# A change to a kernel

A Trainium2 kernel in raw Bass. Each change is traced through the code before it is run; then its result is given, and at the end why.

## The inputs

From the reference program:

~~~python
kernel_name = 'mk_hybrid_d1_jaxref_r4_37da21'
~~~

The reference program's inputs, by name, type and shape:

~~~text
L0_attn_a_x: float32 [2, 2048, 256]
L0_attn_a_Wqkv: float32 [256, 192]
L0_attn_a_Wout: float32 [64, 256]
L0_attn_a_bout: float32 [256]
L0_attn_b_Wq: float32 [256, 256]
L0_attn_b_bq: float32 [256]
L0_attn_b_Wk: float32 [256, 256]
L0_attn_b_bk: float32 [256]
L0_attn_b_Wv: float32 [256, 256]
L0_attn_b_bv: float32 [256]
L0_attn_b_Wo: float32 [256, 256]
L0_attn_b_bo: float32 [256]
L0_ffn_ln_gamma: float32 [256]
L0_ffn_ln_beta: float32 [256]
L0_ffn_abel_w: float32 [256, 256]
L0_ffn_abel_b: float32 [256]
L0_ffn_moe_gate_w: float32 [256, 8]
L0_ffn_moe_gate_b: float32 [8]
L0_ffn_ew1: float32 [8, 256, 512]
L0_ffn_eb1: float32 [8, 512]
L0_ffn_ew2: float32 [8, 512, 256]
L0_ffn_eb2: float32 [8, 256]
L0_ffn_gens: float32 [3, 256, 256]
L0_ffn_gc_w: float32 [512, 1]
L0_ffn_gc_b: float32 [1]
~~~

## The kernel

This version passes the check below. Parts that the changes do not touch are left out, as marked.

~~~python
from contextlib import ExitStack
import concourse.bass as bass
from concourse import mybir
F32, F32R, BF16, I32 = mybir.dt.float32, mybir.dt.float32r, mybir.dt.bfloat16, mybir.dt.int32
ACT, ALU, AX = mybir.ActivationFunctionType, mybir.AluOpType, mybir.AxisListType
P = 128
EPS = 1e-5
BANK = 512
LOWEST = -3.0e38
def build(nc, d, out):
    B, N, C = d["L0_attn_a_x"].shape
    HD = d["L0_attn_a_Wout"].shape[0]
    E, _, H = d["L0_ffn_ew1"].shape
# ... lines 14 to 16 left out
    T = B * N
    NT = T // P
    BT = N // P
    KC = C // P
    HC = H // P
# ... lines 22 to 31 stand in the diff
    with ctx:
        def sb(name, shape, dt=F32):
            return ctx.enter_context(nc.sbuf_tensor(name, shape, dt))
        taken = []
        def sem(name):
            taken.append(nc.alloc_semaphore(name))
            return taken[-1]
# ... lines 39 to 46 left out
        xs = sb("xs", [P, NT, C])
        rows = under("rows", [P, 2, 2, (KC + HC) * P], F32)
        queries = under("queries", [P, 3, 2, KC, BANK], F32)
        xh = sb("xh", [P, NT, CW])
        keys = under("keys", [P, BT // GT, 2, KC, BANK], F32)
        low2_in = under("low2_in", [P, E, HC, C], F32)
        ab = sb("ab", [P, NT, C])
# ... lines 54 to 70 left out
        ident = sb("ident", [P, P])
# ... lines 72 to 74 left out
        onesb = sb("onesb", [P, P], BF16)
        onesf = sb("onesf", [1, P])
        mhalf = sb("mhalf", [P, 2 * GT])
        eidx = sb("eidx", [P, E])
# ... lines 79 to 86 stand in the diff
        shares = under("shares", [P, 2, 2, BANK], F32)
# ... lines 88 to 94 stand in the diff
        high2 = nc.dram_tensor("high2", (E, P, HC * C), F32).ap()
        xs_out = nc.dram_tensor("residual", (NG, P, GT * C), F32).ap()
        ab_out = nc.dram_tensor("dense", (NG, P, GT * C), F32).ap()
        x_in = sem("x_in")
        class Arena:
            def __init__(self, flat):
                self.flat, self.at = flat, 0
            def take(self, *shape, dt=F32, rows=P):
                n = 1
                for s in shape:
                    n *= s
                w = n if dt in (F32, I32) else (n + 1) // 2
                v = self.flat[0:rows, self.at:self.at + w]
                self.at += w
                assert self.at <= self.flat.shape[1], self.at
                if dt != F32:
                    v = v.bitcast(dt)
                if len(shape) == 2:
                    v = v.rearrange("p (a b) -> p a b", a=shape[0])
                if len(shape) == 3:
                    v = v.rearrange("p (a b c) -> p a b c", a=shape[0], b=shape[1])
                return v
        def flat(t):
            return t[:].rearrange("p a b -> p (a b)")
# ... lines 119 to 126 left out
        def psum(b, n=1):
            return bank[:, b:b + n, :].rearrange("p a b -> p (a b)")
        def copy(eng, o, i, scale=1.0):
            return eng.activation(o, i, ACT.Copy, scale=scale)
        def raised(eng, o, i):
            return eng.activation(o, i, ACT.Copy, bias=1.0)
        def weights():
# ... lines 134 to 159 left out
            thr = a2.take(24)
            cmp = a2.take(24)
            sf, scf, scale = a2.take(1), a2.take(1), a2.take(1)
# ... lines 163 to 172 stand in the diff
            g_mx, g_row, g_top, g_all, A_ok, AT_ps, AT_ok = sem("g_mx"), sem("g_row"), sem("g_top"), sem("g_all"), sem("A_ok"), sem("AT_ps"), sem("AT_ok")
            horner_ps, X_ok, s_ok = sem("horner_ps"), sem("X_ok"), sem("s_ok")
            A2_ps, A2_ok, A3_ps, A3_ok, A3T_ps, A3T_ok = (sem("A2_ps"), sem("A2_ok"), sem("A3_ps"), sem("A3_ok"),
                                                          sem("A3T_ps"), sem("A3T_ok"))
            poly_ok, b_ok = sem("poly_ok"), sem("b_ok")
# ... lines 178 to 186 left out
            with nc.Block() as block:
                @block.sync
                def _(sp):
# ... lines 190 to 218 left out
                    for c in range(KC):
                        sp.dma_start(ew1[:, c, :, :], d["L0_ffn_ew1"][:, c * P:(c + 1) * P, :].rearrange("e p h -> p e h")
                                     ).then_inc(w_ew, 16)
# ... lines 222 to 230 stand in the diff
                    def then(ins):
                        nonlocal n
                        n += 1
                        ins.then_inc(order, 1)
                        pool.wait_ge(order, n)
                    def select(t, pattern, base, cm, op, fill):
                        return pool.affine_select(out=t, in_=t, compare_op=op, fill=fill, base=base, pattern=pattern,
                                                  channel_multiplier=cm)
                    pool.iota(ki, pattern=[[1, 24]], base=127, channel_multiplier=0).then_inc(iotas, 1)
# ... lines 240 to 247 stand in the diff
                    pool.memset(onesf[:], 1.0).then_inc(consts, 1)
                    then(pool.memset(eye, 0.0))
# ... lines 250 to 257 stand in the diff
                    select(causal[:], [[-1, P]], 0, 1, ALU.is_ge, LOWEST).then_inc(consts, 1)
# ... lines 259 to 270 left out
                def _(v):
                    n = 0
                    def then(ins):
                        nonlocal n
                        n += 1
                        ins.then_inc(dve, 1)
                        v.wait_ge(dve, n)
                    def parts(o, src, width, rows):
                        r, q = rem[0:rows, 0:width], p2[0:rows, 0:width]
                        then(v.tensor_copy(o[0:rows, :], src))
                        then(v.tensor_tensor(r, src, o[0:rows, :], ALU.subtract))
                        then(v.tensor_copy(q, r))
# ... lines 283 to 294 stand in the diff
                                         apply_absolute_value=True))
# ... lines 296 to 329 left out
                    then(v.tensor_scalar(eb1s, eb1s, 1.0 / C, None, ALU.mult))
# ... lines 331 to 338 stand in the diff
# ... lines 339 to 486 left out
        def after(eng, semaphore, value):
            if not isinstance(value, int) or value >= 1:
                eng.wait_ge(semaphore, value)
        class Norm:
# ... lines 491 to 516 left out
            def roots(self, pool, n, many=1):
                u = n % self.ring
                at = slice(u * 2 * GT, (u + many) * 2 * GT)
                pool.wait_ge(self.arg_ok, 2 * (n + many))
                pool.tensor_tensor(self.roots_[:, at], self.args[:, at], mhalf[:, 0:1].to_broadcast([P, many * 2 * GT]), ALU.pow).then_inc(self.root_ok, 1)
        qT = work[0:HD + 1, 0:T]
        route = Arena(work[:, WORK - ROUTE:WORK])
# ... lines 524 to 534 stand in the diff
# ... lines 535 to 538 left out
            nb = [a.take(GT) for _ in range(2)]
            cm = [a.take(HD, rows=HD) for _ in range(B)]
            nrm = Norm("a", a)
# ... lines 542 to 597 left out
                    def normalise(g):
                        u = g % 2
                        nrm.statistics(v, g, xs[:, g * GT:(g + 1) * GT, :])
                        v.wait_ge(nrm.root_ok, g + 1)
                        v.scalar_tensor_tensor(nb[u], nrm.sum[u], -0.5, nrm.root[u][:, 0, :], ALU.mult, ALU.mult
                                               ).then_inc(nb_ok, 1)
                        v.wait_ge(nb_ok, g + 1)
                        after(v, lnT_ps, g - 1)
                        for t in range(GT):
                            v.tensor_scalar(ln[u][:, t, :], xs[:, g * GT + t, :], nrm.root[u][:, 0, t:t + 1],
                                            nb[u][:, t:t + 1], ALU.mult, ALU.add).then_inc(ln_ok, 1)
# ... lines 609 to 738 left out
        def mixture(r):
            a = Arena(work[:, T:WORK - ROUTE])
            bias = Arena(work[:, T:T + E * C]).take(E, C)
            xT = [a.take(KC, BANK) for _ in range(2)]
            nrm = Norm(f"f{r}", a, 4)
            nb = [a.take(2, GT) for _ in range(2)]
            c1 = [a.take(GT) for _ in range(2)]
            m1, m2, i1 = (a.take(GT) for _ in range(3))
            posf = a.take(2, GT)
# ... lines 748 to 753 stand in the diff
            rt = Arena(work[:, 0:T])
# ... lines 755 to 777 stand in the diff
            if r == 0:
# ... lines 779 to 798 stand in the diff
# ... lines 799 to 801 left out
            FIRST = 2 * RING - 1
            TURNS = (SLOTS - 1 - FIRST) // RING
            HALF = GT // 2
# ... lines 805 to 811 stand in the diff
                run([(j, j % RING, j // RING) for j in range(FIRST)])
                with eng.Fori(0, TURNS) as i:
                    run([(i * RING + k, k % RING, i + k // RING) for k in range(FIRST, FIRST + RING)])
                run([(j, j % RING, j // RING) for j in range(TAIL, SLOTS)])
            def is_last(j):
                return isinstance(j, int) and j == SLOTS - 1
            with nc.Block() as block:
                @block.vector
                def _(v):
                    n = 0
                    def then(ins):
                        nonlocal n
                        n += 1
                        ins.then_inc(dve, 1)
                        v.wait_ge(dve, n)
                    def statistics(g):
                        if r == 0:
                            v.wait_ge(att_ps, g + 1)
                            for h in range(2):
                                x2 = xs[:, g * GT + 2 * h:g * GT + 2 * h + 2, :].rearrange("p t c -> p (t c)")
# ... lines 832 to 838 stand in the diff
                        for k in range(2):
# ... lines 840 to 849 stand in the diff
# ... lines 850 to 853 left out
                    def choose(g):
                        found = lg[g % 2]
# ... lines 856 to 864 stand in the diff
                        v.tensor_tensor(dtop[:, tiles(g)], m2, m1, ALU.subtract).then_inc(d_ok, 1)
                        v.wait_ge(cnt_ok, g + 1)
                        csum = found[:, 0]
                        then(v.tensor_reduce(csum, cnt[g % 2].rearrange("p t e -> p e t"), AX.X, ALU.add))
                        v.tensor_tensor(run[(g + 1) % 2], run[g % 2], csum, ALU.add).then_inc(run_ok, 1)
                        v.wait_ge(run_ok, g + 1)
                    def locate(g):
                        v.wait_ge(rank_ps, g + 1)
                        pos = lg[g % 2]
                        v.tensor_tensor(pos, ranks,
                                        ebase[:].unsqueeze(1).to_broadcast([P, GT, E]), ALU.add).then_inc(pos_ok, 1)
# ... lines 876 to 884 stand in the diff
                                                   accum_out=zab[:, t:t + 1]).then_inc(zab_ok, 1)
# ... lines 886 to 913 stand in the diff
                    then(v.tensor_tensor_scan(tincl, ones[:, 0:E], ntile, 0.0, ALU.mult, ALU.add))
                    sx = cols(sidx[:], E - 1)
                    then(v.tensor_tensor(cmpt, sx, tincl[:, 0:E - 1].unsqueeze(1).to_broadcast([P, SLOTS, E - 1]), ALU.is_ge))
                    then(v.tensor_reduce(texpf, cmpt, AX.X, ALU.add))
                    v.tensor_copy(texp, texpf).then_inc(texp_ok, 1)
# ... lines 919 to 931 stand in the diff
# ... lines 932 to 934 left out
                    v.wait_ge(zab_ok, NT)
                    def copy_x(j, k, turn):
                        v.wait_ge(xhigh_ok, j + 1)
# ... lines 938 to 952 stand in the diff
                        v.wait_ge(dn_ps, j + 1)
                        after(v, y_st[k], 16 * turn)
                        v.tensor_tensor(yr[k][:, 0:C], bank[:, 6 + k % 2, 0:C], bias[:, bass.ds(e, 1), :], ALU.add).then_inc(y_ok, 1)
# ... lines 956 to 961 left out
                    def step(j, k, turn):
# ... lines 963 to 967 left out
                        v.tensor_tensor(f32r(q[:, 1]), bank[:, 4 + k % 2, :], q[:, 0], ALU.subtract).then_inc(hidT_ok, 1)
# ... lines 969 to 978 stand in the diff
                    gate_part(SLOTS - 1, SLOTS - 1)
# ... lines 980 to 1037 left out
                def _(pool):
                    for g in range(4):
                        nrm.roots(pool, g)
# ... lines 1041 to 1078 stand in the diff
                        if r == 1:
# ... lines 1080 to 1097 stand in the diff
                        else:
                            sp.wait_ge(dn_ps, SLOTS)
                        sp.wait_ge(spilled[g % 4], BACK + 16 * len(RETURNED) * (g // 4))
# ... lines 1101 to 1111 left out
                    if r == 1:
                        o = out.rearrange("b (n p) c -> p (b n) c", p=P)
                        for g in range(NG):
                            sp.wait_ge(x2_ok, 2 * (g + 1))
                            sp.dma_start(o[:, tiles(g), :], xs[:, tiles(g), :]).then_inc(o_st, 16)
# ... lines 1117 to 1127 stand in the diff
                                               bias=nb[g % 2][:, 0, t:t + 1]).then_inc(res_ok, 1)
                            act.wait_ge(lg_ps, g + 1)
# ... lines 1130 to 1138 stand in the diff
                    copy(act, bias.rearrange("p e c -> p (e c)"), psum(2, 4)).then_inc(bias_ok, 1)
                    def high_x(j, k):
                        act.wait_ge(xrT_ps, j + 1)
# ... lines 1142 to 1168 left out
                def _(pe):
# ... lines 1170 to 1176 left out
                    def turn(g):
                        pe.wait_ge(xh_ok, GT * (g + 1))
# ... lines 1179 to 1185 stand in the diff
                            last = pe.matmul(o, xT[g % 2][:, c, t * P:(t + 1) * P], abw[:, c, some], start=(c == 0), stop=(c == KC - 1))
                        return last
                    def route(g):
                        pe.wait_ge(xT_ok, g + 1)
                        after(pe, lg_ok, g)
# ... lines 1191 to 1200 stand in the diff
                        after(pe, run_ok, g)
                        after(pe, pos_ok, g)
                        o = ranks
                        pe.matmul(o, tri[:], cnt[g % 2], start=True, stop=False, skip_group_check=True)
                        pe.matmul(o, onesb[:], run[g % 2].unsqueeze(1).to_broadcast([P, GT, E]), start=False, stop=False,
                                  skip_group_check=True)
                        for t in range(GT - 1):
                            m = GT - 1 - t
# ... lines 1209 to 1214 stand in the diff
                        attend(2)
                    for g in range(NG + 1):
                        if g < NG:
                            turn(g)
# ... lines 1219 to 1225 stand in the diff
                            route(g)
# ... lines 1227 to 1241 stand in the diff
                        return pe.value_load(texp[0:1, j:j + 1] if isinstance(j, int) else texp[0:1, bass.ds(j, 1)],
                                             min_val=0, max_val=E - 1)
# ... lines 1244 to 1426 left out
                    def normalise(g):
                        u = g % 2
                        v.wait_ge(nrm.root_ok, g + 1)
                        v.scalar_tensor_tensor(nb, nrm.sum[u], -0.5, nrm.root[u][:, 0, :], ALU.mult, ALU.mult).then_inc(nb_ok, 1)
                        v.wait_ge(nb_ok, g + 1)
                        after(v, lnT_ps, KC * g)
                        for t in range(GT):
                            v.tensor_scalar(ln[:, t, :], xs[:, g * GT + t, :], nrm.root[u][:, 0, t:t + 1],
                                            nb[:, t:t + 1], ALU.mult, ALU.add).then_inc(ln_ok, 1)
# ... lines 1436 to 1752 left out
~~~

## The check

Each version is built for the chip and then run in the instruction-level simulator with its race detector on. The run must end, and the outputs must be finite and agree with the reference within bounds. A version can fail by a data race, a semaphore race, a deadlock, NaN or inf, wrong values, a read of memory that it has not written, or a refusal by the build. The simulator fills memory that was never written with NaN and refuses most reads of bytes that still belong to an earlier tile.

## Change 1, to the kernel above

~~~diff
--- before.py
+++ after.py
@@ -22,10 +22,11 @@
     GT = BANK // P
     NG = NT // GT
     SLOTS = 2 * T // P + E - 1
-    REGION = T + P
+    REGION = NT * P
+    XRING = 4
     CW = C + 2
     WORK = 7168
-    ROUTE = 669
+    ROUTE = 597
     QROW = 32
     DUMPS = 4
     ctx = ExitStack()
@@ -79,8 +80,9 @@
         ebase = sb("ebase", [P, E])
         steps = sb("steps", [P, NT])
         sidx = sb("sidx", [P, SLOTS])
-        zero = sb("zero", [P, CW])
-        token = sb("token", [P, NT])
+        grid = sb("grid", [P, E * NT], BF16)
+        pone = sb("pone", [P, 2])
+        dump = sb("dump", [P, SLOTS + 1])
         ctxm = sb("ctxm", [HD + 1, B, C])
         wout = sb("wout", [HD, C])
         hmask = sb("hmask", [HD, HD])
@@ -88,7 +90,7 @@
         whigh = under("whigh", [P, 6, BANK], F32)
         work = sb("work", [P, WORK])
         bank = ctx.enter_context(nc.psum_tensor("bank", [P, 8, BANK], F32))
-        xg = nc.dram_tensor("slots_in", (E * REGION + P, CW), F32).ap()
+        xn = nc.dram_tensor("normalised", (T, C), F32).ap()
         yg = nc.dram_tensor("results", (2 * T + 2 * P * DUMPS, CW), F32).ap()
         low1 = nc.dram_tensor("low1", (E, P, KC * H), F32).ap()
         low2 = nc.dram_tensor("low2", (E, P, HC * C), F32).ap()
@@ -163,10 +165,11 @@
             sqi = a2.take(1, dt=I32)
             ki = a2.take(24, dt=I32)
             ei, bi = a2.take(E, dt=I32), a2.take(E, dt=I32)
-            ti, ri, zi = a2.take(NT, dt=I32), a2.take(NT, dt=I32), a2.take(1, dt=I32)
+            ti, gi = a2.take(NT, dt=I32), a2.take(E * NT, dt=I32)
+            oi, di = a2.take(2, dt=I32), a2.take(SLOTS + 1, dt=I32)
             ji = a2.take(SLOTS, dt=I32)
+            assert (SLOTS + 1) % DUMPS == 0
             w_small, w_ew, w_gens, w_proj = sem("w_small"), sem("w_ew"), sem("w_gens"), sem("w_proj")
-            zero_ok, zeroed = sem("zero_ok"), sem("blank_tile")
             consts, iotas, order = sem("consts"), sem("iotas"), sem("pool_order")
             drift_ok, ew1_ps, ew1_ok, abw_ps, rows_ok = sem("drift"), sem("ew1_ps"), sem("ew1_centred"), sem("abw_ps"), sem("bias_rows")
             dve = sem("dve_order")
@@ -222,9 +225,8 @@
                     for c in range(HC):
                         sp.dma_start(ew2[:, c, :, :], d["L0_ffn_ew2"][:, c * P:(c + 1) * P, :].rearrange("e p h -> p e h")
                                      ).then_inc(w_ew, 16)
-                    sp.wait_ge(zero_ok, 2)
-                    sp.dma_start(xg[E * REGION:E * REGION + P, :], zero[:]).then_inc(zeroed, 16)
-                    sp.wait_ge(zeroed, 16)
+                    sp.wait_ge(w_small, 16 * 14)
+                    sp.wait_ge(w_ew, 16 * (KC + HC))
                 @block.gpsimd
                 def _(pool):
                     n = 0
@@ -240,8 +242,10 @@
                     pool.iota(ei, pattern=[[1, E]], base=-E, channel_multiplier=0).then_inc(iotas, 1)
                     pool.iota(bi, pattern=[[REGION, E]], base=0, channel_multiplier=0).then_inc(iotas, 1)
                     pool.iota(ti, pattern=[[P, NT]], base=0, channel_multiplier=0).then_inc(iotas, 1)
-                    pool.iota(ri, pattern=[[2 * P, NT]], base=0, channel_multiplier=2).then_inc(iotas, 1)
-                    pool.iota(zi, pattern=[[0, 1]], base=2 * T + 2 * P * (DUMPS - 1), channel_multiplier=2).then_inc(iotas, 1)
+                    pool.iota(gi, pattern=[[1, E * NT]], base=0, channel_multiplier=0).then_inc(iotas, 1)
+                    pool.iota(oi, pattern=[[P, 2]], base=1, channel_multiplier=1).then_inc(iotas, 1)
+                    pool.iota(di, pattern=[[0, (SLOTS + 1) // DUMPS], [2 * P, DUMPS]], base=2 * T + 2, channel_multiplier=2
+                              ).then_inc(iotas, 1)
                     pool.iota(ji, pattern=[[1, SLOTS]], base=0, channel_multiplier=0).then_inc(iotas, 1)
                     then(pool.memset(ident[:], 0.0))
                     select(ident[:], [[-1, P]], 0, 1, ALU.not_equal, 1.0).then_inc(consts, 1)
@@ -250,8 +254,6 @@
                     select(eye, [[P, KC], [-1, C]], 0, 1, ALU.not_equal, 1.0).then_inc(consts, 1)
                     then(pool.memset(identb[:], 0.0))
                     select(identb[:], [[-1, P]], 0, 1, ALU.not_equal, 1.0).then_inc(consts, 1)
-                    then(pool.memset(zero[:], 0.0))
-                    pool.memset(zero[:, C + 1:], -2.0 * P * DUMPS).then_inc(zero_ok, 1)
                     then(pool.memset(tri[:], 1.0))
                     select(tri[:], [[1, P]], 0, -1, ALU.is_gt, 0.0).then_inc(consts, 1)
                     then(pool.memset(causal[:], 0.0))
@@ -283,12 +285,14 @@
                         then(v.tensor_copy(o[QROW:QROW + rows, :], q))
                         then(v.tensor_tensor(r, r, q, ALU.subtract))
                         return v.tensor_copy(o[2 * QROW:2 * QROW + rows, :], r)
-                    v.wait_ge(iotas, 7)
+                    v.wait_ge(iotas, 8)
                     then(v.tensor_scalar(thr.bitcast(I32), ki, 23, None, ALU.logical_shift_left))
                     v.tensor_copy(eidx[:], ei)
                     v.tensor_copy(ebase[:], bi)
                     v.tensor_copy(steps[:], ti)
-                    v.tensor_copy(token[:], ri)
+                    v.tensor_copy(grid[:], gi)
+                    v.tensor_copy(pone[:], oi)
+                    v.tensor_copy(dump[:], di)
                     then(v.tensor_copy(sidx[:], ji))
                     v.wait_ge(w_gens, 16)
                     then(v.tensor_reduce(gsum, gens.rearrange("p m c j -> p (m c) j"), AX.X, ALU.add,
@@ -331,8 +335,6 @@
                     then(v.tensor_scalar(frow, frow, 1.0 / C, None, ALU.mult))
                     parts(eb1p, eb1s, H, E)
                     parts(abbp, frow, C + E, 1).then_inc(rows_ok, 1)
-                    v.wait_ge(zero_ok, 1)
-                    v.tensor_copy(zero[:, C:C + 1], zi).then_inc(zero_ok, 1)
                     for q, i in enumerate((2, 1, 0)):
                         v.wait_ge(b_ok, NROT * (q + 1))
                         for m in range(NROT):
@@ -524,11 +526,8 @@
         zab = route.take(NT)
         oh = route.take(2 * NT, E, dt=BF16).rearrange("p (k t) e -> p k t e", k=2)
         dtop, wts = route.take(NT), route.take(NT, 2)
-        slot = route.take(2, NT, dt=I32)
-        either = route.take(2 * SLOTS)
-        texp, trow = (either[:, q * SLOTS:(q + 1) * SLOTS].bitcast(I32) for q in range(2))
-        texpf = route.take(SLOTS)
-        tails = route.take(E, dt=I32)
+        texp = route.take(SLOTS, dt=I32)
+        takes, gives = route.take(SLOTS, dt=I32), route.take(SLOTS, dt=I32)
         def context():
             a = Arena(flat(ab))
             ln = [a.take(GT, C) for _ in range(2)]
@@ -748,6 +747,9 @@
             i2 = posf[:, 0]
             mine = a.take(2, GT, E)
             eq, cand = mine[:, 0], mine[:, 1]
+            whole_pos = a.take(2 * GT, dt=I32)
+            parts = a.take(2, 2 * GT, dt=I32)
+            lane = [a.take(2, 2 * GT) for _ in range(2)]
             cnt = [a.take(GT, E, dt=BF16) for _ in range(2)]
             run = [a.take(E, dt=BF16) for _ in range(2)]
             lg = [a.take(GT, E) for _ in range(2)]
@@ -755,23 +757,29 @@
             prod = rt.take(C, dt=BF16)
             ones, total = rt.take(NT), rt.take(E)
             done = rt.take(E, dt=I32)
-            ntile, tincl, ends = rt.take(E), rt.take(E), rt.take(E)
+            ntile, tincl = rt.take(E), rt.take(E)
+            tableT = rt.take(2, 2 * P, dt=BF16)
+            chosen = rt.take(2, SLOTS + 1, dt=BF16)
             cmpn, cmpt, weight = rt.take(E, NT), rt.take(SLOTS, E - 1), rt.take(SLOTS, E - 1)
-            tf, row, used = rt.take(SLOTS), rt.take(SLOTS), rt.take(SLOTS)
+            texpf, row, used = rt.take(SLOTS), rt.take(SLOTS), rt.take(SLOTS)
+            second, empty, source, target = (rt.take(SLOTS) for _ in range(4))
             z, gate, shut = ([rt.take(GT) for _ in range(2)] for _ in range(3))
             zz, gw2 = ([rt.take(GT, 2) for _ in range(2)] for _ in range(2))
             RING = 4
             x = Arena(flat(xh))
             x.take(2 * 2 * (KC + HC) * P)
-            xr = [x.take(CW) for _ in range(RING)]
+            xr = [x.take(C) for _ in range(RING)]
             xrT = [rows[:, u, :, 0:KC * P] for u in range(2)]
             hid = [x.take(H) for _ in range(2)]
             hidT = [rows[:, u, :, KC * P:] for u in range(2)]
             yr = [x.take(CW) for _ in range(RING)]
             junk = x.take(C)
-            back = [x.take(1, dt=I32) for _ in range(RING)]
-            spot = [x.take(1) for _ in range(RING)]
             assert RING == DUMPS
+            xa = Arena(flat(xh))
+            xhat = [xa.take(GT, C) for _ in range(XRING)]
+            lanes = [xa.take(2 * GT, 2 * P, dt=BF16) for _ in range(2)]
+            columns = [xa.take(2 * GT, E * NT, dt=BF16) for _ in range(2)]
+            assert E * NT == 2 * P
             cb = Arena(flat(xh))
             res = [cb.take(GT, 2 * CW).rearrange("p t (k c) -> p t k c", k=2) for _ in range(RING)]
             s = lambda name: sem(f"m{r}_" + name)
@@ -779,20 +787,23 @@
                 att_ps, x1_ok = s("att_ps"), s("x1")
             nb_ok, xh_ok, res_ok = s("nb"), s("xh"), s("res")
             xT_ps, xT_ok, ab_ps, gelu_ok, lg_ok = s("xT_ps"), s("xT"), s("dense_ps"), s("gelu"), s("logits")
-            dve, cnt_ok, rank_ps, pos_ok, slot_ok, rows_ok = (s("order"), s("cnt"), s("rank_ps"), s("pos"), s("slot"), s("rows"))
+            dve, cnt_ok, rank_ps, pos_ok, slot_ok = s("order"), s("cnt"), s("rank_ps"), s("pos"), s("slot")
+            hot_ok, tile_ok, table_ps, tableT_ok = s("hot"), s("tile"), s("table_ps"), s("tableT")
+            chosen_ok, found_ps, found_ok = s("chosen"), s("found_ps"), s("found")
             run_ok, d_ok, ed_ok, tot_ps = s("run"), s("d"), s("ed"), s("tot_ps")
             zab_ok = s("zab")
             lg_ps = s("logits_ps")
-            tails_ok, padded, texp_ok, scat = s("tails"), s("padded"), s("texp"), s("scattered")
+            texp_ok = s("texp")
             x_ld = [s(f"x_loaded{k}") for k in range(RING)]
             y_st = [s(f"y_scattered{k}") for k in range(RING)]
-            spot_ok, back_ok, zy_ok = s("spot"), s("back"), s("zy")
+            zy_ok = s("zy")
             xrT_ps, xhigh_ok, xrT_ok, up_ps, hid_ok = s("xrT_ps"), s("xhigh"), s("xrT"), s("up_ps"), s("hid")
             low_ld = s("weights_loaded")
             bias_ps, bias_ok = s("bias_ps"), s("bias")
             WEIGHTS = 48 if r == 1 else 32
             spilled = [s(f"spilled{k}") for k in range(4)]
-            BACK = 32 * NG // 4
+            SPILL = 48
+            BACK = SPILL * NG // 4
             RETURNED = ((xs, xs_out), (ab, ab_out)) if r == 1 else ((xs, xs_out),)
             hidT_ps, hhigh_ok, hidT_ok, dn_ps, y_ok = s("hidT_ps"), s("hhigh"), s("hidT"), s("down_ps"), s("y")
             y_ld = [s(f"results_loaded{k}") for k in range(RING)]
@@ -805,7 +816,11 @@
             assert GT == 4
             TAIL = FIRST + TURNS * RING
             ranks = bank[:, 7, 0:GT * E].rearrange("p (t e) -> p t e", t=GT)
-            logits = bank[:, 6, 0:GT * E].rearrange("p (t e) -> p t e", t=GT)
+            logits = bank[:, 5, 0:GT * E].rearrange("p (t e) -> p t e", t=GT)
+            totals = bank[:, 7, GT * E:GT * E + E]
+            found_at = bank[:, 7, 2 * P:4 * P].rearrange("p (q j) -> p q j", q=2)[:, :, 0:SLOTS]
+            table = bank[:, 6, :]
+            assert GT * E + E <= 2 * P and SLOTS <= P
             tiles = lambda g: slice(g * GT, (g + 1) * GT)
             def over_tiles(eng, step=None, run=None):
                 run = run or (lambda tiles: [step(*t) for t in tiles])
@@ -832,7 +847,7 @@
                                 v.tensor_tensor(x2, x2, bank[:, h, :], ALU.add).then_inc(x1_ok, 1)
                             v.wait_ge(x1_ok, 2 * (g + 1))
                         nrm.statistics(v, g, xs[:, tiles(g), :])
-                    def normalise(g):
+                    def factors(g):
                         u, q = g % 2, g % nrm.ring
                         v.wait_ge(nrm.root_ok, g + 1 if g < 4 else 3 + g // 2)
                         after(v, res_ok, GT * (g - 1))
@@ -840,10 +855,6 @@
                             v.scalar_tensor_tensor(nb[u][:, k, :], nrm.sum[q], -0.5, nrm.root[q][:, k, :], ALU.mult, ALU.mult
                                                    ).then_inc(nb_ok, 1)
                         v.tensor_scalar(c1[u], nrm.root[q][:, 0, :], 1.0, None, ALU.add).then_inc(nb_ok, 1)
-                        v.wait_ge(nb_ok, 3 * (g + 1))
-                        for t in range(GT):
-                            v.tensor_scalar(xh[:, g * GT + t, 0:C], xs[:, g * GT + t, :], nrm.root[q][:, 1, t:t + 1],
-                                            nb[u][:, 1, t:t + 1], ALU.mult, ALU.add).then_inc(xh_ok, 1)
                     eb = eidx[:].unsqueeze(1).to_broadcast([P, GT, E])
                     def best(src, m, i, onehot):
                         then(v.tensor_reduce(m, src, AX.X, ALU.max))
@@ -856,9 +867,6 @@
                         oh1, oh2 = oh[:, 0, tiles(g), :], oh[:, 1, tiles(g), :]
                         v.wait_ge(lg_ok, g + 1)
                         best(found, m1, i1, oh1)
-                        v.scalar_tensor_tensor(xh[:, tiles(g), C], token[:, tiles(g)], float(E), i1, ALU.subtract, ALU.subtract
-                                               ).then_inc(rows_ok, 1)
-                        v.tensor_scalar(xh[:, tiles(g), C + 1], i1, float(E), None, ALU.add).then_inc(rows_ok, 1)
                         then(v.scalar_tensor_tensor(found, oh1, LOWEST, found, ALU.mult, ALU.add))
                         best(found, m2, i2, oh2)
                         v.tensor_tensor(cnt[g % 2], oh1, oh2, ALU.add).then_inc(cnt_ok, 1)
@@ -876,9 +884,21 @@
                         v.wait_ge(pos_ok, g + 1)
                         then(v.tensor_tensor(mine, oh[:, :, tiles(g), :], pos.unsqueeze(1).to_broadcast([P, 2, GT, E]), ALU.mult))
                         then(v.tensor_reduce(posf, mine, AX.X, ALU.add))
-                        v.tensor_copy(slot[:, :, tiles(g)], posf).then_inc(slot_ok, 1)
+                        then(v.tensor_copy(whole_pos, posf.rearrange("p k t -> p (k t)")))
+                        v.tensor_scalar(parts[:, 0], whole_pos, P - 1, None, ALU.bitwise_and)
+                        then(v.tensor_scalar(parts[:, 1], whole_pos, P.bit_length() - 1, None, ALU.logical_shift_right))
+                        after(v, table_ps, g)
+                        v.tensor_copy(lane[g % 2], parts).then_inc(slot_ok, 1)
+                    def hot(g):
+                        u = g % 2
+                        v.wait_ge(slot_ok, g + 1)
+                        for i in range(2 * GT):
+                            v.tensor_scalar(lanes[u][:, i, 0:P], grid[:, 0:P], lane[u][:, 0, i:i + 1], pone[:, i // GT:i // GT + 1],
+                                            ALU.is_equal, ALU.mult).then_inc(hot_ok, 1)
+                            v.tensor_scalar(columns[u][:, i, :], grid[:], lane[u][:, 1, i:i + 1], None, ALU.is_equal
+                                            ).then_inc(hot_ok, 1)
                     def dense_gate(g):
-                        v.wait_ge(gelu_ok, g + 1)
+                        v.wait_ge(gelu_ok, 2 * (g + 1))
                         for t in range(g * GT, (g + 1) * GT):
                             after(v, zab_ok, t)
                             v.scalar_tensor_tensor(prod, ab[:, t, :], 1.0, gcw[:, 1, :], ALU.mult, ALU.mult,
@@ -886,28 +906,28 @@
                     LATE = {NG // 2: (0,), NG // 2 + 1: (1,), NG // 2 + 2: (2, 3)}
                     assert NG == 8
                     then(v.memset(run[0], 0.0))
+                    v.memset(lanes[1][:, 0:2, :], 0.0).then_inc(hot_ok, 1)
                     statistics(0)
                     statistics(1)
-                    normalise(0)
+                    factors(0)
                     statistics(2)
-                    normalise(1)
+                    factors(1)
                     statistics(3)
                     for g in range(NG):
                         choose(g)
                         if g == 0:
                             locate(g)
                         if g + 2 < NG:
-                            normalise(g + 2)
+                            factors(g + 2)
                         if g + 4 < NG:
                             statistics(g + 4)
                         if g >= 1:
                             locate(g)
+                        hot(g)
                         for h in LATE.get(g, ()):
                             dense_gate(h)
                     v.wait_ge(tot_ps, 1)
-                    then(v.tensor_copy(total, bank[:, 6, 0:E]))
-                    then(v.tensor_tensor(ends, total, ebase[:], ALU.add))
-                    v.tensor_copy(tails, ends).then_inc(tails_ok, 1)
+                    then(v.tensor_copy(total, totals))
                     then(v.memset(ones, 1.0))
                     then(v.tensor_tensor(cmpn, cols(total, NT), steps[:].unsqueeze(1).to_broadcast([P, E, NT]), ALU.is_gt))
                     then(v.tensor_reduce(ntile, cmpn, AX.X, ALU.add))
@@ -919,13 +939,22 @@
                     then(v.tensor_tensor(weight, cmpt, ntile[:, 0:E - 1].unsqueeze(1).to_broadcast([P, SLOTS, E - 1]), ALU.mult))
                     then(v.tensor_reduce(row, weight, AX.X, ALU.add))
                     then(v.tensor_tensor(row, sidx[:], row, ALU.subtract))
-                    then(v.tensor_scalar(tf, texpf, float(REGION), float(-E * REGION), ALU.mult, ALU.add))
-                    then(v.scalar_tensor_tensor(row, row, float(P), tf, ALU.mult, ALU.add))
+                    then(v.scalar_tensor_tensor(row, texpf, float(NT), row, ALU.mult, ALU.add))
                     then(v.tensor_scalar(used, sidx[:], tincl[:, E - 1:E], None, ALU.is_lt))
-                    then(v.tensor_tensor(row, row, used, ALU.mult))
-                    then(v.tensor_scalar(row, row, float(E * REGION), None, ALU.add))
-                    v.tensor_copy(trow, row).then_inc(texp_ok, 1)
+                    then(v.scalar_tensor_tensor(row, row, 1.0, used, ALU.add, ALU.mult))
+                    for c in range(2):
+                        v.tensor_scalar(chosen[:, c, 0:SLOTS], row, pone[:, c:c + 1], None, ALU.is_equal).then_inc(chosen_ok, 1)
                     v.tensor_scalar(done, tincl, 1.0, None, ALU.max).then_inc(texp_ok, 1)
+                    v.wait_ge(found_ps, 1)
+                    v.tensor_scalar(second, found_at[:, 0, :], P + 0.5, None, ALU.is_gt)
+                    v.tensor_scalar(empty, found_at[:, 0, :], 0.5, None, ALU.is_lt)
+                    then(v.tensor_copy(target, found_at[:, 0, :]))
+                    then(v.scalar_tensor_tensor(source, found_at[:, 1, :], float(P), target, ALU.mult, ALU.add))
+                    then(v.scalar_tensor_tensor(source, second, float(-P), source, ALU.mult, ALU.add))
+                    v.tensor_scalar(takes, source, -1.0, 0.0, ALU.add, ALU.max).then_inc(found_ok, 1)
+                    then(v.tensor_tensor(empty, empty, dump[:, 0:SLOTS], ALU.mult))
+                    then(v.scalar_tensor_tensor(target, source, 2.0, second, ALU.mult, ALU.add))
+                    v.scalar_tensor_tensor(gives, empty, -2.0, target, ALU.add, ALU.add).then_inc(found_ok, 1)
                     v.wait_ge(ed_ok, 1)
                     then(v.tensor_scalar(wts[:, :, 0], dtop, 1.0, None, ALU.add))
                     then(v.reciprocal(wts[:, :, 0], wts[:, :, 0]))
@@ -938,15 +967,6 @@
                         after(v, up_ps, j - 1)
                         q = xrT[k % 2]
                         v.scalar_tensor_tensor(f32r(q[:, 1]), bank[:, k % 2, 0:C], 1.0, q[:, 0], ALU.add, ALU.subtract).then_inc(xrT_ok, 1)
-                    def route_back(j, k, turn):
-                        b = k % RING
-                        after(v, y_st[b], 16 * turn)
-                        e = texpf[:, j:j + 1] if isinstance(j, int) else texpf[:, bass.ds(j, 1)]
-                        v.scalar_tensor_tensor(spot[b], xr[b][:, C + 1:], -2.0 * P * b, xr[b][:, C:C + 1], ALU.max, ALU.add
-                                               ).then_inc(spot_ok, 1)
-                        v.wait_ge(spot_ok, j + 1)
-                        v.scalar_tensor_tensor(back[b], xr[b][:, C + 1:], e, spot[b], ALU.not_equal, ALU.add
-                                               ).then_inc(back_ok, 1)
                     def results_part(j, k, turn):
                         e = v.value_load(texp[0:1, j:j + 1] if isinstance(j, int) else texp[0:1, bass.ds(j, 1)],
                                          min_val=0, max_val=E - 1)
@@ -969,10 +989,7 @@
                         if not isinstance(j, int) or j >= 1:
                             results_part(j - 1, (k - 1) % RING, turn if k >= 1 else turn - 1)
                             gate_part(j - 1, k - 1)
-                        if not is_last(j):
-                            route_back(j + 1, k + 1, turn + (k + 1) // RING)
                     copy_x(0, 0, 0)
-                    route_back(0, 0, 0)
                     v.wait_ge(bias_ok, 1)
                     over_tiles(v, step)
                     results_part(SLOTS - 1, (SLOTS - 1) % RING, (SLOTS - 1) // RING)
@@ -1041,38 +1058,42 @@
                     for h in range(NG):
                         if h % 2 == 1 and h + 3 < NG:
                             nrm.roots(pool, h + 3, 2)
-                        pool.wait_ge(rows_ok, 2 * (h + 1))
                         pool.wait_ge(slot_ok, h + 1)
-                        for t in range(h * GT, (h + 1) * GT):
-                            for k in range(2):
-                                pool.indirect_dma_start(out=xg, out_offset=bass.IndirectOffsetOnAxis(ap=slot[:, k, t:t + 1], axis=0),
-                                                        in_=xh[:, t, :], in_offset=None).then_inc(scat, 16)
-                    pool.wait_ge(texp_ok, 2)
-                    pool.wait_ge(padded, 16 * E)
-                    pool.wait_ge(scat, 16 * 2 * NT)
+                        if h == 1:
+                            pool.wait_ge(table_ps, 1)
+                        for i in range(2 * GT):
+                            pool.tensor_scalar(lanes[h % 2][:, i, P:], grid[:, 0:P], lane[h % 2][:, 0, i:i + 1], float(h * GT + i % GT),
+                                               ALU.is_equal, ALU.mult).then_inc(tile_ok, 1)
+                    for k in range(4):
+                        pool.wait_ge(spilled[k], BACK)
+                    pool.wait_ge(found_ok, 1)
                     def fetch(j):
-                        at = pool.value_load(trow[0:1, j:j + 1], min_val=0, max_val=E * REGION)
-                        pool.dma_start(xr[j % RING], xg[bass.ds(at, P), :]).then_inc(x_ld[j % RING], 16)
+                        pool.indirect_dma_start(out=xr[j % RING], out_offset=None, in_=xn,
+                                                in_offset=bass.IndirectOffsetOnAxis(ap=takes[:, j:j + 1], axis=0)
+                                                ).then_inc(x_ld[j % RING], 16)
                     for j in range(RING):
                         fetch(j)
                     for j in range(SLOTS):
                         if j + RING < SLOTS:
-                            pool.wait_ge(back_ok, j + 1)
+                            pool.wait_ge(xrT_ps, j + 1)
                             fetch(j + RING)
                         pool.wait_ge(zy_ok, j + 1)
-                        pool.wait_ge(back_ok, j + 1)
-                        pool.indirect_dma_start(out=yg, out_offset=bass.IndirectOffsetOnAxis(ap=back[j % RING], axis=0),
+                        pool.wait_ge(found_ok, 2)
+                        pool.indirect_dma_start(out=yg, out_offset=bass.IndirectOffsetOnAxis(ap=gives[:, j:j + 1], axis=0),
                                                 in_=yr[j % RING], in_offset=None).then_inc(y_st[j % RING], 16)
                 @block.sync
                 def _(sp):
-                    def spill(g):
+                    def spill_rows(g):
+                        sp.wait_ge(xh_ok, GT * (g + 1))
+                        sp.dma_start(xn.rearrange("(t p) c -> p t c", p=P)[:, tiles(g), :], xhat[g % XRING]).then_inc(spilled[g % 4], 16)
                         sp.wait_ge(res_ok, GT * (g + 1))
                         sp.dma_start(xs_out[g], xs[:, tiles(g), :].rearrange("p t c -> p (t c)")).then_inc(spilled[g % 4], 16)
-                        sp.wait_ge(gelu_ok, g + 1)
+                    def spill_dense(g):
+                        sp.wait_ge(gelu_ok, 2 * (g + 1))
                         sp.dma_start(ab_out[g], ab[:, tiles(g), :].rearrange("p t c -> p (t c)")).then_inc(spilled[g % 4], 16)
                     def fetch_weights(e):
                         after(sp, low_ld, WEIGHTS * e)
-                        sp.wait_ge(spilled[e % 4], 32 * (e // 4 + 1))
+                        sp.wait_ge(spilled[e % 4], SPILL * (e // 4 + 1))
                         sp.wait_ge(zab_ok, GT * (e + 1))
                         sp.dma_start(low1_in[:, e].rearrange("p c h -> p (c h)"), low1[e]).then_inc(low_ld, 16)
                         sp.dma_start(low2_in[:, e].rearrange("p h c -> p (h c)"), low2[e]).then_inc(low_ld, 16)
@@ -1080,18 +1101,18 @@
                             sp.dma_start(ew2[:, :, e, :], high2[e].rearrange("p (h c) -> p h c", h=HC)).then_inc(low_ld, 16)
                     assert E == NG
                     EARLY = 2
-                    for g in range(NG):
-                        spill(g)
-                        if 0 <= g - 3 < EARLY:
-                            fetch_weights(g - 3)
-                    sp.wait_ge(tails_ok, 1)
-                    for e in range(E):
-                        at = sp.value_load(tails[0:1, e:e + 1], min_val=e * REGION, max_val=e * REGION + T)
-                        sp.dma_start(xg[bass.ds(at, P), :], zero[:]).then_inc(padded, 16)
+                    assert XRING == 4
+                    for g in range(NG + 1):
+                        if g < NG:
+                            spill_rows(g)
+                        if g >= 1:
+                            spill_dense(g - 1)
+                        if 0 <= g - 4 < EARLY:
+                            fetch_weights(g - 4)
                     sp.wait_ge(x_ld[RING - 1], 16)
                     for e in range(EARLY, E):
                         fetch_weights(e)
-                    sp.wait_ge(texp_ok, 3)
+                    sp.wait_ge(texp_ok, 2)
                     for g in range(NG):
                         if g < E - 1:
                             sp.wait_ge(dn_ps, sp.value_load(done[0:1, g:g + 1], min_val=1, max_val=SLOTS))
@@ -1117,11 +1138,28 @@
                         sp.wait_ge(o_st, 16 * NG)
                 @block.scalar
                 def _(act):
+                    def normalise(g):
+                        u, q = g % 2, g % nrm.ring
+                        act.wait_ge(nb_ok, 3 * (g + 1))
+                        after(act, xT_ps, g - XRING + 1)
+                        after(act, spilled[g % 4], SPILL * (g // 4))
+                        for t in range(GT):
+                            act.activation(xhat[g % XRING][:, t, :], xs[:, g * GT + t, :], ACT.Identity, scale=nrm.root[q][:, 1, t:t + 1],
+                                           bias=nb[u][:, 1, t:t + 1]).then_inc(xh_ok, 1)
+                    def gelu(g, h):
+                        act.wait_ge(ab_ps, 2 * g + h + 1)
+                        i = slice(g * GT + h * HALF, g * GT + (h + 1) * HALF)
+                        act.activation(ab[:, i, :].rearrange("p t c -> p (t c)"), bank[:, 4, :], ACT.Gelu).then_inc(gelu_ok, 1)
+                    normalise(0)
+                    normalise(1)
                     for g in range(NG + 1):
                         if g < NG:
                             act.wait_ge(xT_ps, g + 1)
-                            after(act, ab_ps, g - 1)
+                            after(act, ab_ps, 2 * (g - 1))
                             raised(act, xT[g % 2].rearrange("p c n -> p (c n)"), psum(2, 2)).then_inc(xT_ok, 1)
+                        if g >= 1:
+                            gelu(g - 1, 0)
+                        if g < NG:
                             act.wait_ge(xh_ok, GT * (g + 1))
                             for t in range(GT):
                                 act.activation(xs[:, g * GT + t, :], xs[:, g * GT + t, :], ACT.Identity, scale=c1[g % 2][:, t:t + 1],
@@ -1130,9 +1168,11 @@
                             after(act, slot_ok, g - 1)
                             copy(act, lg[g % 2], logits).then_inc(lg_ok, 1)
                         if g >= 1:
-                            act.wait_ge(ab_ps, g)
-                            act.activation(ab[:, tiles(g - 1), :].rearrange("p t c -> p (t c)"), psum(4, 2), ACT.Gelu
-                                           ).then_inc(gelu_ok, 1)
+                            gelu(g - 1, 1)
+                        if g + 2 < NG:
+                            normalise(g + 2)
+                    act.wait_ge(table_ps, NG + 1)
+                    copy(act, tableT.rearrange("p c q -> p (c q)"), table).then_inc(tableT_ok, 1)
                     act.wait_ge(d_ok, NG)
                     act.activation(dtop, dtop, ACT.Exp).then_inc(ed_ok, 1)
                     act.wait_ge(bias_ps, 1)
@@ -1179,7 +1219,7 @@
                         after(pe, xT_ok, g)
                         for c in range(KC):
                             for t in range(GT):
-                                last = pe.transpose(bank[:, 2 + c, t * P:(t + 1) * P], xh[:, g * GT + t, c * P:(c + 1) * P], ident[:])
+                                last = pe.transpose(bank[:, 2 + c, t * P:(t + 1) * P], xhat[g % XRING][:, t, c * P:(c + 1) * P], ident[:])
                         last.then_inc(xT_ps, 1)
                     def times(o, g, t, some):
                         for c in range(KC):
@@ -1191,10 +1231,10 @@
                         for t in range(GT):
                             last = times(logits[:, t, :], g, t, slice(C, C + E))
                         last.then_inc(lg_ps, 1)
-                    def dense(g):
-                        after(pe, gelu_ok, g)
-                        for t in range(GT):
-                            last = times(bank[:, 4 + t // 2, t % 2 * C:(t % 2 + 1) * C], g, t, slice(0, C))
+                    def dense(g, h):
+                        after(pe, gelu_ok, 2 * g + h)
+                        for t in range(HALF):
+                            last = times(bank[:, 4, t * C:(t + 1) * C], g, h * HALF + t, slice(0, C))
                         last.then_inc(ab_ps, 1)
                     def rank(g):
                         pe.wait_ge(cnt_ok, g + 1)
@@ -1209,6 +1249,18 @@
                             last = pe.matmul(o[:, t + 1:, :], onesb[:], cnt[g % 2][:, t:t + 1, :].to_broadcast([P, m, E]),
                                              start=False, stop=(t == GT - 2), skip_group_check=True)
                         last.then_inc(rank_ps, 1)
+                    def enter(g):
+                        u = g % 2
+                        pe.wait_ge(hot_ok, 4 * GT * (g + 1) + 1)
+                        pe.wait_ge(tile_ok, 2 * GT * (g + 1))
+                        for i in range(2 * GT):
+                            for c in range(2):
+                                last = pe.matmul(table[:, c * 2 * P:(c + 1) * 2 * P], columns[u][:, i, c * P:(c + 1) * P], lanes[u][:, i, :],
+                                                 start=False, stop=(g == NG - 1 and i == 2 * GT - 1), skip_group_check=True)
+                        last.then_inc(table_ps, 1)
+                    pe.wait_ge(hot_ok, 1)
+                    pe.matmul(table, onesb[:], lanes[1][:, 0:2, :].rearrange("p a b -> p (a b)"), start=True, stop=False,
+                              skip_group_check=True).then_inc(table_ps, 1)
                     if r == 0:
                         attend(0)
                         attend(1)
@@ -1219,7 +1271,9 @@
                         if r == 0 and g + 3 < NG:
                             attend(g + 3)
                         if g >= 2:
-                            dense(g - 1)
+                            enter(g - 2)
+                        if g >= 2:
+                            dense(g - 1, 0)
                         if g == 1:
                             rank(0)
                         if g < NG:
@@ -1227,15 +1281,25 @@
                         if g >= 2:
                             rank(g - 1)
                         if g == 1:
-                            dense(0)
+                            dense(0, 0)
+                        if g >= 1:
+                            dense(g - 1, 1)
                     pe.wait_ge(run_ok, NG)
                     pe.wait_ge(lg_ok, NG)
-                    pe.matmul(bank[:, 6, 0:E], onesb[:], run[NG % 2], start=True, stop=True).then_inc(tot_ps, 1)
+                    pe.wait_ge(pos_ok, NG)
+                    pe.matmul(totals, onesb[:], run[NG % 2], start=True, stop=True).then_inc(tot_ps, 1)
+                    enter(NG - 1)
                     pe.wait_ge(xT_ok, NG)
-                    pe.wait_ge(gelu_ok, NG)
+                    pe.wait_ge(gelu_ok, 2 * NG)
                     for e in range(E):
                         last = pe.matmul(bank[:, 2 + e // 2, e % 2 * C:(e % 2 + 1) * C], sel[:, e, :], eb2p[:], start=True, stop=True)
                     last.then_inc(bias_ps, 1)
+                    pe.wait_ge(tableT_ok, 1)
+                    pe.wait_ge(chosen_ok, 2)
+                    for q in range(2):
+                        for c in range(2):
+                            last = pe.matmul(found_at[:, q, :], tableT[:, c, q * P:(q + 1) * P], chosen[:, c, 0:SLOTS], start=(c == 0), stop=(c == 1))
+                    last.then_inc(found_ps, 1)
                     pe.wait_ge(bias_ok, 1)
                     pe.wait_ge(texp_ok, 1)
                     def expert(j):
~~~

### Trace

1. Hunks in order.
- Sizes: REGION becomes NT*P, XRING=4, ROUTE goes from 669 to 597.
- Buffers: `zero` and `token` go; `grid`, `pone`, `dump` come. DRAM `xg` becomes `xn`.
- Weights: new iotas `gi`, `oi`, `di`; `iotas` wait 7→8; `zero_ok` and `zeroed` removed.
- Route arena: `texp`, `takes`, `gives`. Mixture arena: `whole_pos`, `parts`, `lane`; overlays `xhat`, `lanes`, `columns` in xh.
- PSUM: logits in bank 5, dense in bank 4 by halves, table in bank 6, ranks, totals and found in bank 7.
- Vector: `factors`, `locate`, `hot`, the table lookup; `route_back` removed.
- Pool: tile halves of `lanes`, gathers by `takes`, scatters by `gives`. Sync: rows spilled too, SPILL=48. Scalar: `normalise`, half `gelu`. PE: `enter`, found matmuls.

2. Sizes. NG=8 and GT=4 give NT=32 and T=4096; E=8 and SLOTS=71. C=256, since half a dense group fills 512 columns. The route lines shown take 32 + 256 + 96 + 3·71 = 597, exactly ROUTE; the old ones took 669. The mixture arena gains 72 words and adds 8+16+32 = 56, so it fits. In xh, 4·1024 + 2·1024 + 2·1024 = 8192 against 32·258 = 8256. The `a2` arena gains about 297 words; its extent is left out.

3. Iotas: ki, ei, bi, ti, gi, oi, di, ji make 8, matching `wait_ge(iotas, 8)`. `(SLOTS+1)` = 72 divides by 4. Each new constant is copied before the first Block ends.

4. Table arithmetic. A position is at most 32767; `& 127` gives the lane and `>> 7` the column, 0..255. `grid` holds 0..255 in bf16, exact. `pone` is p+1 and p+129; the maximum 256 is exact in bf16. The table holds token part plus one in columns 0..127 of each half and the tile number (≤31) in 128..255. `row` is e·32 + tile + 1, or 0 when unused, compared against 1..256. For a second choice, source = tile·128 + (p+129) − 128 = token+1, takes = token, gives = 2(token+1)+1−2 = 2·token+1. An empty lane gives takes 0 and gives 2T + 2p + 256·(j%4), at most 9214, below the 9216 rows of `yg`. These agree with the removed `ri` numbering.

5. Are `lanes`, `columns` and `lane` overwritten early? `locate(g)` has `after(v, table_ps, g)`. The first matmul makes table_ps 1 and `enter(k)` makes it k+2, so at g=2 the value 2 means `enter(0)` finished. Enter(0) waited for hot_ok 17 and tile_ok 8, so Vector and Pool had also finished with `lane[0]`. Pool's h=2 starts after slot_ok 3, behind that same wait. For the zeroed `lanes[1]`, Vector's locate(1) waits table_ps 1 and Pool has `if h == 1: pool.wait_ge(table_ps, 1)`. hot_ok gets 1 + 16 per group, matching `4 * GT * (g + 1) + 1`.

6. Scalar now reads `nrm.root[q]`; could Pool's `roots(4, 2)` overwrite slots 0 and 1 first? It waits for statistics(5), which follows factors(3), and that waits `res_ok` 8. Residual group 1 comes after normalise(1) on Scalar, whose queue is strict FIFO, with `xh_ok` waited too. For roots(6, 2), statistics(7) follows factors(5), which needs res_ok 16. `nb` and `c1` reuse at g needs res_ok 4(g−1), which is res(g−2).

7. xhat ring. normalise(4) waits xT_ps 1 (turn(0) has read slot 0) and spilled[0] ≥ 48. Three DMAs of group 0 give exactly 48. Can group 4's increments meet that wait? spill_rows(4) needs xh_ok 20, which follows normalise(4)'s wait, so no. fetch_weights(0), issued later with a wait of 48, comes after the value was already reached. The last groups bring each semaphore to 96 = BACK.

8. Does the new order stall? At iteration 1 PE does turn(1), in mixture(0) also attend(4), then rank(0), route(1), dense(0,0), dense(0,1). Scalar does xT_ok 2, gelu(0,0) on ab_ps 1, residual, logits, gelu(0,1) on ab_ps 2. Route(1) needs xT_ok 2 and lg_ok 1, both already given. Dense(0,1) needs gelu_ok 1. normalise(2), at the end of Scalar's iteration 0, needs factors(2), which follows locate(0) and so rank(0); turn(1) needs xh_ok 8 from the two early normalises and xT_ok 1, which Scalar gives before normalise(2). At iteration 3, enter(1) needs hot(1), fed by rank(1) in iteration 2; dense(2,0) needs gelu_ok 4. normalise(7), in iteration 5, needs spilled[3] 48, and spill_dense(3) is issued before fetch_weights(0) blocks on zab_ok. At iteration 8 there are enter(6), dense(7,0), rank(7) and dense(7,1). Then enter(7) raises table_ps to 9, which Scalar awaits. No cycle appears.

9. PSUM banks. Bank 4: `after(pe, gelu_ok, 2 * g + h)` orders each half against its GELU. Bank 5: bias matmuls come after lg_ok 8. Bank 6: the table is copied before tableT_ok, which PE awaits before the experts. Bank 7: totals waits pos_ok 8; found waits chosen_ok 2, which follows Vector's copy of totals. Down matmul 1 in bank 7 needs Vector's hidT work, after its found reads. Accumulation: table is opened once with start over all 512 columns, then start=False, so no bits are cleared midway. The two found groups run one after the other, and the second start only clears bits of a finished group.

10. Overlay of xr. It starts at word 3072, inside xhat[3]. Pool waits all spilled counts at 96 and found_ok 1, and found_ps follows turn(7), so both readers are done. Refill of xr[j%4] waits `xrT_ps`; after the removal of route_back the printed readers of xr are gone except PE's transposes. That increment's line is left out. gives rows of dump repeat every 4 slots, but zy_ok for j+4 sits behind Vector's y_st wait, so the earlier scatter has landed.

11. Removed waits. `back_ok`, `rows_ok`, `padded`, `scat` and `tails_ok` lose both ends in the printed lines. texp_ok falls from 3 to 2 increments and Sync waits for 2. Pool waits found_ok 2 before reading `gives`. `then(...)` separates source, target and empty on Vector, where a later instruction's wait covers the earlier unmarked ones by FIFO.

12. Operand rules. Pool touches only SBUF. The bitwise ops have int32 in and out. The two pointer scalars in `hot` are both fp32. Vector's found reads take one PSUM input each. Offsets are [P,1] int32 in SBUF.

13. Weighing: no fault was followed to an end. The riskiest new access is Scalar's read of `nrm.root` beside Pool's ring reuse, closed by `after(v, res_ok, GT * (g - 1))` in `factors`. What remains is unseen: the `a2` extent, the semaphore total, and left-out readers of removed names. The forecast is a pass.

Verdict before the run: it passes the check (chance of passing: 77 in 100).

### Result

The version passed the check. It also gave the right result on a Trainium2 chip.

## Why change 1 passed

A near version failed with a data race:

~~~text
PsumBankConflict: PSUM bank conflict (core 0): Activation READ(bank) and the earlier PE WRITE(bank) both use PSUM bank 7, partitions 0-31, and nothing orders them: the earlier instruction is PE instruction #692 and engine Activation is only synchronized with PE instructions through #687.
Prior Instruction I-4447 :  PE Matmult out=[dt.float32@bank_set+3608:[[4096, 128], [1, 8]]] in=[dt.bfloat16@work_set+12944:[[14336, 128], [1, 8]], dt.bfloat16@onesb_set:[[128, 128], [1, 128]]] start_tensor_calc=False stop_tensor_calc=True tile_size=(128, 128) tile_position=(0, 0)  update:S[m0_rank_ps]++1
[cut]
~~~

From that version to this one (the hunks that bear on the fault; 7 others are left out):

~~~diff
--- before.py
+++ after.py
@@ -817,9 +817,9 @@
             TAIL = FIRST + TURNS * RING
             ranks = bank[:, 7, 0:GT * E].rearrange("p (t e) -> p t e", t=GT)
-            logits = bank[:, 7, GT * E:2 * GT * E].rearrange("p (t e) -> p t e", t=GT)
-            totals = bank[:, 7, 2 * GT * E:2 * GT * E + E]
+            logits = bank[:, 5, 0:GT * E].rearrange("p (t e) -> p t e", t=GT)
+            totals = bank[:, 7, GT * E:GT * E + E]
             found_at = bank[:, 7, 2 * P:4 * P].rearrange("p (q j) -> p q j", q=2)[:, :, 0:SLOTS]
             table = bank[:, 6, :]
-            assert 2 * GT * E + E <= 2 * P and SLOTS <= P
+            assert GT * E + E <= 2 * P and SLOTS <= P
             tiles = lambda g: slice(g * GT, (g + 1) * GT)
             def over_tiles(eng, step=None, run=None):
@@ -1147,4 +1147,8 @@
                             act.activation(xhat[g % XRING][:, t, :], xs[:, g * GT + t, :], ACT.Identity, scale=nrm.root[q][:, 1, t:t + 1],
                                            bias=nb[u][:, 1, t:t + 1]).then_inc(xh_ok, 1)
+                    def gelu(g, h):
+                        act.wait_ge(ab_ps, 2 * g + h + 1)
+                        i = slice(g * GT + h * HALF, g * GT + (h + 1) * HALF)
+                        act.activation(ab[:, i, :].rearrange("p t c -> p (t c)"), bank[:, 4, :], ACT.Gelu).then_inc(gelu_ok, 1)
                     normalise(0)
                     normalise(1)
@@ -1227,8 +1232,8 @@
                             last = times(logits[:, t, :], g, t, slice(C, C + E))
                         last.then_inc(lg_ps, 1)
-                    def dense(g):
-                        after(pe, gelu_ok, g)
-                        for t in range(GT):
-                            last = times(bank[:, 4 + t // 2, t % 2 * C:(t % 2 + 1) * C], g, t, slice(0, C))
+                    def dense(g, h):
+                        after(pe, gelu_ok, 2 * g + h)
+                        for t in range(HALF):
+                            last = times(bank[:, 4, t * C:(t + 1) * C], g, h * HALF + t, slice(0, C))
                         last.then_inc(ab_ps, 1)
                     def rank(g):
~~~

The tightest place is PSUM bank 7. On PE, `route(g)` ends with `lg_ps`, and `rank(g - 1)` follows from iteration 2 on. Scalar meanwhile runs `copy(act, lg[g % 2], logits)`. `rank` waits on `cnt_ok`, `run_ok` and `pos_ok`, none of which follows that copy of the new logits.

The near version had `logits = bank[:, 7, GT * E:2 * GT * E]`, in one bank with `ranks`. Its message names an Activation read and a PE write with `S[m0_rank_ps]++1`. The output offset 3608 is 7·512 + 24, the last tile of `ranks`. PE is ordered only through #687. `rank` issues five matmuls, so #687 is likely the end of `route` and #692 the end of `rank`. The columns differ, but the PSUM page's rule goes by bank and 32-partition quadrant.

Here `logits = bank[:, 5, 0:GT * E]` keeps the copy out of bank 7, whose routing reader is then Vector, covered by `after(pe, pos_ok, g)`. Bank 5 is free because `dense(g, h)` uses bank 4 alone, one half at a time, under `after(pe, gelu_ok, 2 * g + h)`. The kernel before the change had logits in bank 6 and ranks in bank 7, which protected the same order.

The trace in hindsight. The forecast was right. Step 9 comes nearest: it goes through the banks and orders each half of bank 4 by its GELU. It never asks whether Scalar's logits copy can overlap `rank`, and for bank 5 it names only the bias matmuls, so the risk that the near version shows was not closed in words. Recounted: 597 route words, 56 added to the mixture arena, 8192 of 8256 in xh, `hot_ok` 17, `table_ps` 9, the largest `gives` 9214. Steps 2, 10 and 13 leave the `a2` extent, the line that increments `xrT_ps`, the semaphore total and unseen readers open; the pass settles these for the build and simulator, and the correct chip run agrees.

To carry over. When a change moves PSUM regions, list for each bank and quadrant every engine that touches it, and require a wait between two engines even where their columns are disjoint.
